# A change to a kernel

A Trainium2 kernel in Tile. Each change is traced through the code before it is run; then its result is given, and at the end why.

## The inputs

From the reference program:

~~~python
kernel_name = 'mk_flamingo_gated_d2_seqx_r8_fbb3c4'
~~~

The reference program's inputs, by name, type and shape:

~~~text
x: float32 [16, 128, 256]
ctx_2048: float32 [16, 128, 256]
g_xattn: float32 [2]
g_ffn: float32 [2]
L0_ffn_W_syn: float32 [1024, 256]
L0_ffn_b_syn: float32 [1024]
L0_ffn_W_out: float32 [256, 1024]
L0_ffn_b_out: float32 [256]
L0_ffn_gamma: float32 [256]
L0_ffn_beta: float32 [256]
L1_xattn_ssm_kernel: float32 [16, 256]
L1_xattn_D: float32 [16]
L1_ffn_gate_w: float32 [64, 256]
L1_ffn_w_gate_up: float32 [64, 352, 256]
L1_ffn_w_down: float32 [64, 256, 176]
L1_ffn_ws_gate_up: float32 [704, 256]
L1_ffn_ws_down: float32 [256, 352]
~~~

## The kernel

This version passes the check below. Parts that the changes do not touch are left out, as marked.

~~~python
from contextlib import ExitStack
import concourse.bass as bass
import concourse.tile as tile
from concourse import mybir
from concourse.masks import make_identity
from concourse._compat import with_exitstack
FP = mybir.dt.float32
AF = mybir.ActivationFunctionType
ALU = mybir.AluOpType
AX = mybir.AxisListType
PSUM = bass.MemoryType.PSUM
DRAM = bass.MemoryType.DRAM
P = 128
B, S, D = 16, 128, 256
GB = 4
NG = B // GB
GT = GB * S
NC = D // P
N_SYN = 1024
NSC = N_SYN // P
TOP_SYN = max(1, int(N_SYN * (1.0 - 0.9)))
H, HD = 16, 8
E, TOP_K, FFN = 64, 6, 176
SHARED = 2 * FFN
ROUTED_CH = E * FFN // P
MOE_CH = ROUTED_CH + -(-SHARED // P)
W_COLS = 3 * D
EPS = 1e-5
ROUND = 12582912.0
LOWEST = -3.0e38
def bcast(ap, axis, n):
    out = ap.unsqueeze(axis)
    shape = list(out.shape)
    shape[axis] = n
    return out.to_broadcast(shape)
CAP = 256
SEG = 384
OVER = 4
ROW = D + E + 1
DUMP = B * S
N_ACC = 4
CLOSED = 48
ALL = B * S + P
NT = B * S // P
FA = 112
FB = FFN - FA
SYNC = mybir.DependencyInfo(mybir.DependencyClass.Sync, mybir.DependencyReason.DATA)
I32 = mybir.dt.int32
GU = 4 * FFN
AHEAD = 3
PAIR = 2
GROUPS = ((0, 1), (2, 3), (4, 5), (6,), (7,))
AIM = 94.0
Z_GUESS = 1.27
GAINS = (200.0, 250.0, 300.0)
MB_TIME = 3.4
LANDING = 2.0
HOP = 0.1
TABLE = 1.3
LATE_STORE = 1.5
LATE_SHARED = 1.0
# ... lines 62 to 80 left out
):
    nc = tc.nc
    const = ctx.enter_context(tc.tile_pool(name="const", bufs=1))
    grp = ctx.enter_context(tc.tile_pool(name="grp", bufs=2))
    one = ctx.enter_context(tc.tile_pool(name="one", bufs=1))
    work = ctx.enter_context(tc.tile_pool(name="work", bufs=2))
    small = ctx.enter_context(tc.tile_pool(name="small", bufs=4))
    wts = ctx.enter_context(tc.tile_pool(name="wts", bufs=4))
    moe = ctx.enter_context(tc.tile_pool(name="moe", bufs=3))
    dram = ctx.enter_context(tc.tile_pool(name="dram", bufs=2, space=DRAM))
    ps_a = ctx.enter_context(tc.tile_pool(name="ps_a", bufs=2, space=PSUM))
    ps_m = ctx.enter_context(tc.tile_pool(name="ps_m", bufs=2, space=PSUM))
    ps_o = ctx.enter_context(tc.tile_pool(name="ps_o", bufs=1, space=PSUM))
    def psum(name):
        return ps_a.tile([P, 512], FP, tag="ps", name=name)
    def load_group(g):
        xs = one.tile([P, GB, D], FP, tag="xs", name=f"xs_{g}")
        cs = one.tile([P, GB, D], FP, tag="cs", name=f"cs_{g}")
        b0 = g * GB
        nc.sync.dma_start(xs, x[b0 : b0 + GB].rearrange("b s d -> s b d"))
        nc.sync.dma_start(cs, cx[b0 : b0 + GB].rearrange("b s d -> s b d"))
        return xs, cs
    first = load_group(0)
    ident = const.tile([P, P], FP, name="ident")
    make_identity(nc, ident)
    flip = const.tile([P, P], FP, name="flip")
# ... lines 107 to 116 left out
    ones = const.tile([P, P], FP, name="ones")
    nc.vector.memset(ones, 1.0)
    eps = const.tile([P, 1], FP, name="eps")
    nc.vector.memset(eps, EPS)
    gates = const.tile([P, 4], FP, name="gates")
    nc.sync.dma_start(gates[:, 0:2], g_xattn.partition_broadcast(P))
    nc.sync.dma_start(gates[:, 2:4], g_ffn.partition_broadcast(P))
    tg = const.tile([P, 4], FP, name="tg")
    nc.scalar.activation(tg, gates, AF.Tanh)
    tg_attn0, tg_attn1 = tg[:, 0:1], tg[:, 1:2]
    tg_ffn0, tg_ffn1 = tg[:, 2:3], tg[:, 3:4]
    ws = const.tile([P, NC, N_SYN], FP, name="ws")
    wo = const.tile([P, NSC, D], FP, name="wo")
    bs_b = const.tile([P, N_SYN], FP, name="bs_b")
    bo_b = const.tile([P, D], FP, name="bo_b")
    gam_b = const.tile([P, D], FP, name="gam_b")
    bet_b = const.tile([P, D], FP, name="bet_b")
    gate_w = const.tile([P, NC, E], FP, name="gate_w")
    toe = const.tile([P, H, 2, P], FP, name="toe")
    cd_b = const.tile([P, H], FP, name="cd_b")
    raw = one.tile([P, 2 * NC * N_SYN + H * 2 * P], FP, tag="kv", name="raw")
# ... lines 138 to 144 left out
    nc.scalar.dma_start(bo_b, b_out.partition_broadcast(P))
    nc.scalar.dma_start(gam_b, gamma.partition_broadcast(P))
    nc.scalar.dma_start(bet_b, beta.partition_broadcast(P))
    nc.scalar.dma_start(gate_w, gate_t.rearrange("(c p) e -> p c e", p=P))
    nc.scalar.dma_start(cd_b, conv_d.partition_broadcast(P))
    nc.sync.dma_start(
        hankel,
        bass.AP(
# ... lines 153 to 157 left out
    sums = const.tile([P, 2], FP, name="sums")
# ... lines 159 to 164 left out
    scale = const.tile([P, 2], FP, name="scale")
    nc.vector.tensor_scalar_mul(scale, tot[:, :2], 1.0 / (N_SYN * D))
    inv = const.tile([P, 2], FP, name="inv")
# ... lines 168 to 171 left out
    ):
# ... lines 173 to 176 left out
        eng.tensor_tensor(q, q, w_raw, ALU.add)
    nc.vector.tensor_scalar_mul(gam_b, gam_b, tg_ffn0)
    nc.vector.tensor_scalar_mul(bet_b, bet_b, tg_ffn0)
    for h0 in range(0, H, 2):
        pt = psum(f"pt_{h0}")
# ... lines 182 to 195 left out
    def norm_scales(src, tag):
        st = small.tile([P, GB, 6], FP, tag="st", name=f"st_{tag}")
        mv = small.tile([P, GB, 2], FP, tag="mv", name=f"mv_{tag}")
        for j in range(GB):
            nc.vector.bn_stats(st[:, j, :], src[:, j, :])
        for j in range(GB):
            nc.vector.bn_aggr(mv[:, j, :], st[:, j, :])
        rs = small.tile([P, GB], FP, tag="rs", name=f"rs_{tag}")
        nc.scalar.activation(rs, mv[:, :, 1], AF.Sqrt, bias=eps)
        nc.vector.reciprocal(rs, rs)
        return mv, rs
    def layernorm(src, tag):
        mv, rs = norm_scales(src, tag)
        y = work.tile([P, GB, D], FP, tag="ln", name=f"ln_{tag}")
        for j in range(GB):
            nc.vector.tensor_scalar(
                y[:, j, :], src[:, j, :], mv[:, j, 0:1], rs[:, j : j + 1],
                ALU.subtract, ALU.mult,
            )
        return y
    def transposed(src, name):
        pt = psum(name)
        for c in range(NC):
            nc.tensor.transpose(
                pt[:, c * P : (c + 1) * P], src[:, c * P : (c + 1) * P], ident
            )
        return pt[:, : NC * P].rearrange("p (c t) -> p c t", c=NC)
    def before_moe(g, loaded, result):
        xs, cs = loaded
        ctx_t = one.tile([P, NC, GB, S], FP, tag="ctx_t", name=f"ctx_t_{g}")
        q1 = layernorm(xs, f"q_{g}")
        x1 = one.tile([P, GB, D], FP, tag="x1", name=f"x1_{g}")
        yield
        for j in range(GB):
# ... lines 230 to 240 left out
            nmax = small.tile([P, NC], FP, tag="nmax", name=f"nmax_{g}_{j}")
            nc.vector.tensor_reduce(nmax, psc, AX.X, ALU.max)
            nc.vector.tensor_scalar_mul(nmax, nmax, -(D**-0.5))
            ex = work.tile([P, NC, D], FP, tag="ex", name=f"ex_{g}_{j}")
            den = small.tile([P, NC], FP, tag="den", name=f"den_{g}_{j}")
# ... lines 246 to 255 left out
            vt = work.tile([P, NC, S], FP, tag="vt", name=f"vt_{g}_{j}")
            nc.vector.tensor_tensor(
                vt, ctx_t[:, :, j, :], bcast(den, 2, S), ALU.mult
            )
            po = psum(f"pao_{g}_{j}")
# ... lines 261 to 270 left out
        yn = one.tile([P, GB, D], FP, tag="yn", name=f"yn_{g}")
        for j in range(GB):
            pt = transposed(h1[:, j, :], f"pht_{g}_{j}")
            h1t = work.tile([P, NC, S], FP, tag="h1t", name=f"h1t_{g}_{j}")
            nc.scalar.copy(h1t, pt)
            z = work.tile([P, N_SYN], FP, tag="z", name=f"z_{g}_{j}")
# ... lines 277 to 289 left out
            hb = work.tile([P, D], FP, tag="hb", name=f"hb_{g}_{j}")
            nc.gpsimd.tensor_tensor(hb, h1[:, j, :], bo_b, ALU.add)
            yield
            rest = work.tile([P, N_SYN], FP, tag="rest", name=f"rest_{g}_{j}")
            src, left = z, TOP_SYN
            while True:
                m8 = small.tile([P, 8], FP, tag="m8", name=f"m8_{g}_{j}_{left}")
# ... lines 297 to 302 left out
            thr = small.tile([P, 1], FP, tag="thr", name=f"thr_{g}_{j}")
            nc.vector.tensor_scalar_max(thr, m8[:, left - 1 : left], 0.0)
            hid = work.tile([P, N_SYN], FP, tag="rest", name=f"hid_{g}_{j}")
            nc.vector.scalar_tensor_tensor(hid, z, thr, z, ALU.is_ge, ALU.mult)
            hid_t = work.tile([P, NSC, P], FP, tag="hid_t", name=f"hid_t_{g}_{j}")
# ... lines 308 to 333 left out
        q3t = one.tile([P, NC, GB, S], FP, tag="q3t", name=f"q3t_{g}")
# ... lines 335 to 338 left out
        kv = one.tile([P, NC, H, GB, HD * HD], FP, tag="kv", name=f"kv_{g}")
# ... lines 340 to 349 left out
        o3t = one.tile([P, NC, GB, S], FP, tag="yn", name=f"o3t_{g}")
        for h in range(H):
# ... lines 352 to 357 left out
            pr = work.tile([P, NC * GB, HD, HD], FP, tag="pr", name=f"pr_{g}_{h}")
# ... lines 359 to 372 left out
        x3 = grp.tile([P, GB, D], FP, tag="x3", name=f"x3_{g}")
# ... lines 374 to 382 left out
        h4t = grp.tile([P, NC, GT], FP, tag="h4t", name=f"h4t_{g}")
        comb_t = one.tile([E, GT], FP, tag="comb_t", name=f"comb_t_{g}")
        yield
        for j in range(GB):
# ... lines 387 to 394 left out
            nm = small.tile([P, 1], FP, tag="nm", name=f"nm_{g}_{j}")
            nc.vector.tensor_reduce(nm, pl[:, :E], AX.X, ALU.max, negate=True)
            sc2 = work.tile([P, E + 2], FP, tag="sc", name=f"sc_{g}_{j}")
            nc.gpsimd.memset(sc2[:, E:], -2.0)
            sc = sc2[:, :E]
            sd = small.tile([P, 1], FP, tag="sd", name=f"sd_{g}_{j}")
# ... lines 401 to 403 left out
            t8 = small.tile([P, 8], FP, tag="t8", name=f"t8_{g}_{j}")
            nc.vector.max(t8, sc)
            tsum = small.tile([P, 1], FP, tag="tsum", name=f"tsum_{g}_{j}")
# ... lines 407 to 410 left out
            mk = work.tile([P, E + 2], FP, tag="mk", name=f"mk_{g}_{j}")
            nc.vector.match_replace(mk, t8, sc2, -1.0)
            cb = work.tile([P, E], FP, tag="cb", name=f"cb_{g}_{j}")
# ... lines 414 to 419 left out
        comb_d = dram.tile([E, GT], FP, tag="comb_d", name=f"comb_d_{g}")
        nc.sync.dma_start(comb_d, comb_t)
        result[g] = (x3, h4t, comb_d)
    def experts(g, x3, h4t, comb_d):
        acc = [ps_o.tile([P, GT], FP, tag=f"acc{c}", name=f"acc{c}_{g}") for c in range(NC)]
        def down(ch, w, act):
            for c in range(NC):
                nc.tensor.matmul(
                    acc[c],
                    w[:, 2 * D + c * P : 2 * D + (c + 1) * P],
                    act,
                    start=(ch == 0),
                    stop=(ch == MOE_CH - 1),
                )
        last = None
        for ch in range(MOE_CH):
            w = wts.tile([P, W_COLS], FP, tag="w", name=f"w_{g}_{ch}")
            nc.sync.dma_start(w, moe_w[ch])
            routed = ch < ROUTED_CH
            if routed:
                cw = wts.tile([P, GT], FP, tag="cw", name=f"cw_{g}_{ch}")
                f = ch * P
                while f < (ch + 1) * P:
                    e = f // FFN
                    n = min((e + 1) * FFN, (ch + 1) * P) - f
                    r = f - ch * P
                    nc.sync.dma_start(
                        cw[r : r + n, :], comb_d[e : e + 1, :].to_broadcast([n, GT])
                    )
                    f += n
            pg = ps_m.tile([P, GT], FP, tag="pg", name=f"pg_{g}_{ch}")
            pu = ps_m.tile([P, GT], FP, tag="pu", name=f"pu_{g}_{ch}")
# ... lines 452 to 461 left out
            act = moe.tile([P, GT], FP, tag="act", name=f"act_{g}_{ch}")
            sg = moe.tile([P, GT], FP, tag="sg", name=f"sg_{g}_{ch}")
# ... lines 464 to 472 left out
        acc_s = one.tile([P, NC, GT], FP, tag="acc_s", name=f"acc_s_{g}")
        nc.scalar.copy(acc_s[:, 0, :], acc[0])
        nc.vector.tensor_copy(acc_s[:, 1, :], acc[1])
        res = one.tile([P, GB, D], FP, tag="res", name=f"res_{g}")
        for j in range(GB):
# ... lines 478 to 484 left out
            )
        nc.sync.dma_start(
            out[g * GB : (g + 1) * GB].rearrange("b s d -> s b d"), res
        )
# ... lines 489 to 502 left out
def flamingo_gated_kernel(ctx: ExitStack, tc: tile.TileContext, *args):
    flag = fast_path(tc, *args)
    with tc.If(flag != 0):
        general_path(tc, *args)
class Made:
    def __init__(self, ap, ready=True, at=0.0):
        self.ap, self.ready, self.w, self.r = ap, ready, at, at
class Ring:
    def __init__(self, name, aps):
        self.name, self.free, self.turn = name, [Made(ap) for ap in aps], 0
    def put(self, made):
        self.free.append(made)
    def can(self, turn=None):
        return bool(self.free) and turn in (None, self.turn)
    def get(self):
        self.turn += 1
        first = min(self.free, key=lambda m: max(m.w, m.r))
        self.free.remove(first)
        return first
def issue(gens):
# ... lines 523 to 525 left out
        def __init__(self, gen, rank, parent=None):
            self.gen, self.rank, self.parent, self.left = gen, rank, parent, 0
            self.step(None)
        def step(self, value):
            try:
                self.next = self.gen.send(value)
            except StopIteration:
                self.next = ("end",)
    live = [Stream(gen, i) for i, gen in enumerate(gens)]
    def settle():
        moved = True
        while moved:
            moved = False
            for s in sorted(live, key=lambda s: s.rank):
                kind = s.next[0]
                if kind == "get" and s.next[1].can(*s.next[2:]):
                    s.step(s.next[1].get())
                elif kind == "wait" and all(m.ready for m in s.next[1]):
                    s.step(None)
                elif kind == "join":
# ... lines 546 to 558 left out
    def start_of(s):
        _, engine, cost, _, reads, writes, extra, _ = s.next
        t = free[engine]
        for m in reads:
            t = max(t, m.w + HOP)
        for m in writes:
            t = max(t, m.w + HOP, m.r + HOP)
        if engine == "ACT" and isinstance(extra, str) and extra != table[0]:
            t += TABLE
        return t
# ... lines 569 to 610 left out
):
    nc = tc.nc
    dram = ctx.enter_context(tc.tile_pool(name="f_dram", bufs=1, space=DRAM))
    keep = ctx.enter_context(tc.tile_pool(name="f_keep", bufs=1))
    slots_d = dram.tile([(E + 1) * SEG, ROW], FP, name="slots_d")
    acc_d = [dram.tile([ALL, D], FP, name=f"acc{k}_d") for k in range(N_ACC)]
    flag_d = dram.tile([1, 1], I32, name="flag_d")
    by_expert = [dram.tile([P, GU], FP, name=f"we_{e}") for e in range(E)]
    ident = keep.tile([P, P], FP, name="ident")
    make_identity(nc, ident)
    blank = keep.tile([P, ROW], FP, name="blank")
    nc.gpsimd.memset(blank, 0.0)
    nc.gpsimd.iota(
        blank[:, D + E :].bitcast(I32), pattern=[[0, 1]], base=DUMP, channel_multiplier=1
    )
    fills = []
    def clear():
        slots_by_tile = slots_d.rearrange("(t p) r -> p t r", p=P)
        n_fill = (E + 1) * SEG // P
        for t0 in range(0, n_fill, 65):
            n = min(65, n_fill - t0)
            fills.append(
                nc.sync.dma_start(slots_by_tile[:, t0 : t0 + n, :], bcast(blank, 1, n))
            )
        for k in range(N_ACC):
            nc.sync.dma_start(
                acc_d[k].rearrange("(t p) d -> p t d", p=P), bcast(blank[:, :D], 1, ALL // P)
            )
    def lay_out():
        for e in range(E):
            we = by_expert[e]
            for f0, n_f in ((0, FA), (FA, FB)):
                done = 0
                while done < n_f:
# ... lines 645 to 647 left out
                    if f0 == 0:
                        to = we[:, : 4 * FA].rearrange("p (k u) -> p k u", k=4)
                        nc.sync.dma_start(
                            to[:, :, done : done + n],
                            src.rearrange("p k c u -> p (k c) u")[:, :, r : r + n],
                        )
                    else:
                        to = we[:, 4 * FA :].rearrange("p (c k u) -> p c k u", c=NC, k=2)
                        for c in range(NC):
                            nc.sync.dma_start(
                                to[:, c, :, done : done + n], src[:, :, c, r : r + n]
                            )
                    done += n
    scatters = []
    marks = keep.tile([P, E], FP, name="marks")
    first_slot = keep.tile([P, E], FP, name="first_slot")
# ... lines 664 to 667 left out
    gates = keep.tile([P, 4], FP, name="gates")
    tg = keep.tile([P, 4], FP, name="tg")
    xs_all = [keep.tile([P, PAIR, D], FP, name=f"xs{i}") for i in range(NT // PAIR)]
    worst = keep.tile([P, PAIR], FP, name="worst")
    nc.vector.memset(worst, 0.0)
    ones = keep.tile([P, P], FP, name="ones")
    nc.vector.memset(ones, 1.0)
    last = ctx.enter_context(tc.tile_pool(name="f_last", bufs=1))
    with ExitStack() as front:
        const = front.enter_context(tc.tile_pool(name="f_const", bufs=1))
        ps_a = front.enter_context(tc.tile_pool(name="f_ps", bufs=1, space=PSUM))
        def sb(name, shape, dtype=FP, pool=const):
            return pool.tile(shape, dtype, name=name)
        def ring(name, n, shape, dtype=FP, pool=const):
            return Ring(name, [sb(f"{name}{i}", shape, dtype, pool) for i in range(n)])
        eps = sb("eps", [P, 1], pool=last)
        nc.vector.memset(eps, EPS)
        tg_attn0, tg_attn1 = tg[:, 0:1], tg[:, 1:2]
        tg_ffn0, tg_ffn1 = tg[:, 2:3], tg[:, 3:4]
        flip = sb("flip", [P, P])
        before = sb("before", [P, P], pool=last)
# ... lines 689 to 691 left out
        bo_b = sb("bo_b", [P, D])
        gam_b = sb("gam_b", [P, D])
        bet_b = sb("bet_b", [P, D])
        gate_w = sb("gate_w", [P, NC, E], pool=last)
# ... lines 696 to 698 left out
        guess = sb("guess", [P, 1])
        step = sb("step", [P, len(GAINS)])
        start = sb("start", [P, len(GAINS)])
        ranks = sb("ranks", [P, 2 * 8])
        nc.gpsimd.iota(
# ... lines 704 to 740 left out
        banks = Ring("bank", [ps_a.tile([P, 512], FP, name=f"bank{i}") for i in range(8)])
        xs_r = Ring("xs", xs_all)
        cs_r = ring("cs", 3, [P, PAIR, D])
        turned_r = ring("turned", 8, [P, NC, GB, S], pool=last)
        ctx_n, q3t_n = Ring("ctx_n", [None] * 3), Ring("q3t_n", [None] * 2)
# ... lines 746 to 748 left out
        ht_r = ring("ht", 3, [P, NC, S])
        h1_r = ring("h1", 4, [P, PAIR, D])
        z_r = Ring("z", [])
        hid_r = Ring("hid", [])
# ... lines 753 to 761 left out
        shw = sb("shw", [P, n_sh, W_COLS], pool=last)
        n_of = [len(pairs) * PAIR for pairs in GROUPS]
        group_of = {p: g for g, pairs in enumerate(GROUPS) for p in pairs}
        last_g = len(GROUPS) - 1
        def view(made, g):
            n = NC * n_of[g] * S
            return made.ap.rearrange("p c b s -> p (c b s)")[:, :n].rearrange(
                "p (c b s) -> p c b s", c=NC, s=S
            )
        def op(engine, cost, fn, reads=(), writes=(), table=None, late=0.0):
            return ("op", engine, cost, fn, reads, writes, table, late)
        def later(what, late):
            return what[:7] + (late,)
        def dve(n, fn, reads=(), writes=(), unit=1.1e-3):
            return op("DVE", 0.14 + n * unit, fn, reads, writes)
        def act(n, fn, reads=(), writes=(), table=None, total=False):
            return op("ACT", 0.22 + n * 0.9e-3 + 0.2 * total, fn, reads, writes, table)
        def pool(n, fn, reads=(), writes=()):
            return op("POOL", 0.1 + n * 2.2e-3, fn, reads, writes)
        def pe(n, fn, reads=(), writes=()):
            return op("PE", 0.02 + n * 1.7e-3, fn, reads, writes)
        def pe_turn(fn, reads=(), writes=()):
            return op("PE", 0.12, fn, reads, writes)
        def load(to, what, mb, made, queue=None):
            q = queue or nc.sync
            return op(
                "ACT" if queue else "SP", 0.1, lambda: q.dma_start(to, what), (),
                [made], ("dma", MB_TIME * mb),
            )
        done = {}
        def event(key):
            return done.setdefault(key, Made(None, False))
        xs_of, cs_of = {}, {}
        def load_pair(p, queue=None):
            xs, cs = (yield ("get", xs_r, p)), (yield ("get", cs_r, p))
            rows = slice(p * PAIR, (p + 1) * PAIR)
            yield load(xs.ap, x[rows].rearrange("b s d -> s b d"), 0.25, xs, queue)
            yield load(cs.ap, cx[rows].rearrange("b s d -> s b d"), 0.25, cs, queue)
            xs_of[p], cs_of[p] = xs, cs
            event(("loaded", p)).ready = True
        def loads():
            yield from load_pair(0)
# ... lines 804 to 807 left out
            yield load(wo_raw, w_out_t.rearrange("(c p) d -> p c d", p=P), 1, raw_w[1])
            yield load(bs_b, b_syn.partition_broadcast(P), 0.5, raw_t[0])
            yield from load_pair(2)
            for made, (to, what, mb) in zip(raw_t[1:], (
                (bo_b, b_out.partition_broadcast(P), 0.1),
                (gam_b, gamma.partition_broadcast(P), 0.1),
                (bet_b, beta.partition_broadcast(P), 0.1),
                (cd_b, conv_d.partition_broadcast(P), 0),
# ... lines 816 to 830 left out
        def later_loads():
            for p in range(3, NT // PAIR):
                yield from load_pair(p, nc.scalar)
        coming = lambda n: [Made(None, False) for _ in range(n)]
        raw_w, raw_t, late_w = coming(2), coming(6), coming(2)
        w_ready, (gates_m, tg_m) = coming(2), coming(2)
        def setup():
            V, A = nc.vector, nc.scalar
            yield ("wait", [event(("loaded", 0))])
            yield act(4, lambda: A.activation(tg, gates, AF.Tanh), [gates_m], [tg_m], "exp")
            yield from ternary(0, ws_raw, ws)
            sq = by_row[0]
# ... lines 843 to 850 left out
                )
            yield act(
                N_SYN,
                lambda: A.activation(
                    sq, bs_b, AF.Square, scale=P**-0.5, accum_out=moments[:, 2:3]
                ),
                raw_t, [s], None, True,
            )
            yield act(
                N_SYN,
                lambda: A.activation(sq, bs_b, AF.Copy, scale=1.0 / P, accum_out=moments[:, 3:4]),
                raw_t, [s], None, True,
            )
            b = yield ("get", banks)
            yield pe(4, lambda: nc.tensor.matmul(b.ap[:, :4], ones, moments), [s], [b])
            yield dve(
                3, lambda: V.tensor_reduce(spread, b.ap[:, 0:3], AX.X, ALU.add), [b], [s]
            )
# ... lines 869 to 882 left out
            )
            for k, gain in enumerate(GAINS):
                yield dve(
                    1,
# ... lines 887 to 895 left out
            )
            event("set up").ready = True
        def ternary(i, w_raw, q):
            V, m = nc.vector, Made(None)
# ... lines 900 to 923 left out
        def setup_2():
            V, A = nc.vector, nc.scalar
            yield ("wait", [event("set up")])
            yield from ternary(1, wo_raw, wo)
            s = Made(None)
            for i in range(4):
                (z_r if i < 3 else hid_r).put(Made(by_row[i], True, w_ready[1].w))
            yield dve(D, lambda: V.tensor_scalar_mul(gam_b, gam_b, tg_ffn0), raw_t + [tg_m], [s])
            yield dve(D, lambda: V.tensor_scalar_mul(bet_b, bet_b, tg_ffn0), [s], [s])
            for h0 in range(0, H, 2):
                b = yield ("get", banks)
                yield pe(
                    512,
                    lambda: nc.tensor.matmul(
                        b.ap, flip, hankel[:, h0 : h0 + 2, :].rearrange("p h c -> p (h c)")
                    ),
                    raw_t, [b],
                )
                yield act(
                    512,
                    lambda: A.copy(toe[:, h0 : h0 + 2].rearrange("p h k l -> p (h k l)"), b.ap),
                    [b], [s],
                )
# ... lines 947 to 956 left out
            for i in range(4, 8):
                (z_r if i < 6 else hid_r if i < 7 else rest_r).put(Made(by_row[i], True, s.w))
            event("toe").w, event("toe").ready = s.w, True
        def norm(srcs, sm, reads):
            n = len(srcs)
# ... lines 962 to 964 left out
            V = nc.vector
# ... lines 966 to 979 left out
        def normed(to, src, rs, nb, j, reads, writes):
            return act(
                D + 150,
                lambda: nc.scalar.activation(
                    to, src, AF.Identity, scale=rs[:, j : j + 1], bias=nb[:, j : j + 1]
                ),
                reads, writes,
            )
# ... lines 988 to 1003 left out
        def attention(p, j, xs, cs, q1, ctx):
            g = group_of[p]
            jj = (p - GROUPS[g][0]) * PAIR + j
            turned_ctx = view(ctx, g)[:, :, jj, :]
            yield from transposed(cs.ap[:, j, :], cs, turned_ctx, ctx)
# ... lines 1009 to 1058 left out
            yield dve(
# ... lines 1060 to 1062 left out
                ),
                [b, tg_m], [xs],
            )
            banks.put(b)
# ... lines 1067 to 1094 left out
        def thresholds(zs, sm, marked):
            V, G, n = nc.vector, nc.gpsimd, PAIR
            cut = lambda k: sm.ap[:, n * k : n * (k + 1)]
            at, seen_n, ahead, low, rank, thr, far, off = (cut(k) for k in range(8))
# ... lines 1099 to 1101 left out
            yield pool(2, lambda: G.tensor_copy(at, guess.to_broadcast([P, n])), [], [sm])
            for k in range(len(GAINS) + 1):
                seen = yield ("get", seen_r)
                for j in range(n):
# ... lines 1106 to 1114 left out
                if k == 0:
                    fn = lambda: V.tensor_scalar(
                        at, seen_n, step[:, 0:1], start[:, 0:1], ALU.mult, ALU.add
                    )
                elif k < len(GAINS):
                    fn = lambda: V.scalar_tensor_tensor(
                        at, seen_n, step[:, k : k + 1], ahead, ALU.mult, ALU.add
# ... lines 1122 to 1126 left out
                yield dve(2, fn, [sw], [sm])
                if k + 1 < len(GAINS):
                    yield dve(
                        2,
                        lambda: V.tensor_scalar(ahead, at, start[:, k + 1 : k + 2], None, ALU.add),
                        [], [],
                    )
                elif k + 1 == len(GAINS):
                    yield dve(2, lambda: V.tensor_scalar_mul(low, at, -1.0), [], [])
            rests = []
# ... lines 1137 to 1226 left out
        def pair(p):
            yield ("wait", [event(("loaded", p))])
            xs, cs = xs_of[p], cs_of[p]
            both = range(PAIR)
# ... lines 1231 to 1233 left out
            if p == GROUPS[g][0]:
                permit = yield ("get", ctx_n, g)
                ctx_of[g] = (yield ("get", turned_r)), permit
                event(("ctx", g)).ready = True
            yield ("wait", [event(("ctx", g))])
            ctx, _ = ctx_of[g]
            heads = []
# ... lines 1241 to 1254 left out
            for j in both:
                zs.append((yield ("get", z_r)))
            yield ("wait", [event("set up")])
            yield ("join", [synapses(j, h1, zs[j]) for j in both])
            for j in both:
# ... lines 1260 to 1268 left out
            def answer(j):
                yield ("wait", [marked[j]])
                yield from answers(j, h1, marked[j].ap)
            yield ("join", [thresholds(zs, sm, marked)] + [answer(j) for j in both])
# ... lines 1273 to 1283 left out
            if p == GROUPS[g][0]:
                permit = yield ("get", q3t_n, g)
                q3t_of[g] = (yield ("get", turned_r)), permit
                event(("q3t", g)).ready = True
            yield ("wait", [event(("q3t", g))])
            q3t, _ = q3t_of[g]
            for j in both:
# ... lines 1291 to 1299 left out
        def products():
            for g, pairs in enumerate(GROUPS):
                yield ("wait", [event(("turned", p)) for p in pairs])
                yield from products_of(g)
        def pairs_of(kv, g):
            n = NC * 4 * n_of[g] * HD * HD
            return kv.ap.rearrange("p c h b k -> p (c h b k)")[:, :n].rearrange(
                "p (c h b k) -> p c h b k", c=NC, h=4, k=HD * HD
            )
        def products_of(g):
            ctx, permit = ctx_of[g]
            for h0 in range(0, H, 4):
                kv = yield ("get", kv_r)
                for c in range(NC):
                    for j in range(n_of[g]):
# ... lines 1315 to 1317 left out
                        yield pool(
                            D,
                            lambda: nc.gpsimd.tensor_tensor(
# ... lines 1321 to 1323 left out
                                bcast(heads, 3, HD),
                                bcast(heads, 2, HD),
                                ALU.mult,
                            ),
                            [ctx], [kv],
                        )
                kv_of[g, h0] = kv
                event(("kv", g, h0)).ready = True
            turned_r.put(ctx)
            ctx_n.put(permit)
        def head(g, h, kv, q3t, o3t):
# ... lines 1335 to 1350 left out
            yield dve(
                2 * half,
                lambda: nc.vector.tensor_tensor(
                    pr.ap[:, : NC * n],
                    b.ap[:, : 2 * half].rearrange("p (r k i) -> p r k i", i=HD, k=HD),
                    bcast(qh, 2, HD),
                    ALU.mult,
                ),
# ... lines 1359 to 1372 left out
        def group(g):
            yield ("wait", [event(("queries", p)) for p in GROUPS[g]] + [event("toe")])
            (q3t, permit), o3t = q3t_of[g], (yield ("get", turned_r))
            for h0 in range(0, H, 4):
                yield ("wait", [event(("kv", g, h0))])
                kv = kv_of[g, h0]
                def heads(hs):
                    for h in hs:
                        yield from head(g, h, kv, q3t, o3t)
# ... lines 1382 to 1384 left out
            q3t_n.put(permit)
            x_of = lambda j: (xs_of[GROUPS[g][j // PAIR]], j % PAIR)
            for j in range(n_of[g]):
                xs, i = x_of(j)
# ... lines 1389 to 1407 left out
        def routing(g, x_of):
            V, A = nc.vector, nc.scalar
            sm, h4t = (yield ("get", small_r)), (yield ("get", turned_r))
            n = n_of[g]
            srcs = [x_of(j)[0].ap[:, x_of(j)[1], :] for j in range(n)]
            rs, nb = yield from norm(srcs, sm, [x_of(j)[0] for j in range(0, n, PAIR)])
            rows = []
            for j in range(n):
# ... lines 1416 to 1418 left out
                yield pool(
                    1,
                    lambda: nc.gpsimd.iota(
                        row.ap[:, D + E :].bitcast(I32), pattern=[[0, 1]],
                        base=(GROUPS[g][0] * PAIR + j) * P, channel_multiplier=1,
                    ),
                    [], [row],
# ... lines 1426 to 1429 left out
            h4t_of[g] = h4t
            event(("h4t", g)).ready = True
            yield from route(g, sm, h4t, rows)
        def route(g, sm, h4t, rows):
            V, A = nc.vector, nc.scalar
# ... lines 1435 to 1465 left out
            yield dve(
                n * E,
                lambda: V.tensor_tensor(sc[:, :, :E], sc[:, :, :E], bcast(sd, 2, E), ALU.mult),
                [sm], [rt],
            )
# ... lines 1471 to 1536 left out
            def store(j, k):
# ... lines 1538 to 1547 left out
                for fill in fills:
                    tc.add_manual_dep(put.ins, fill.ins.name, SYNC, reason="filled before")
# ... lines 1550 to 1553 left out
                        "POOL", 1.3, lambda: store(j, k), [at, rows[j]], [rows[j]],
                        late=0.0 if g == last_g else LATE_STORE,
                    )
                row_r.put(rows[j])
            at_r.put(at)
        def shared():
            yield ("wait", [event(("queries", NT // PAIR - 1))])
            for g in range(len(GROUPS)):
                yield ("wait", [event(("h4t", g))])
                inner, value = shared_of(g), None
                while True:
                    try:
                        what = inner.send(value)
                    except StopIteration:
                        break
                    value = yield (later(what, LATE_SHARED) if what[0] == "op" else what)
        def shared_of(g):
            h4t, x_of = h4t_of[g], lambda j: (xs_of[GROUPS[g][j // PAIR]], j % PAIR)
            n_t = n_of[g] * S
            held = [(yield ("get", z_r))]
            held.append((yield ("get", z_r)))
            acts = [
                (held[k // 2], held[k // 2].ap[:, (k % 2) * n_t : (k % 2 + 1) * n_t])
                for k in range(n_sh)
            ]
            turned_x = view(h4t, g)
            for ch in range(n_sh):
                pg, pu = (yield ("get", banks)), (yield ("get", banks))
                for k, b in enumerate((pg, pu)):
                    for c in range(NC):
                        yield pe(
                            n_t,
                            lambda: nc.tensor.matmul(
                                b.ap[:, :n_t], shw[:, ch, k * D + c * P : k * D + (c + 1) * P],
                                turned_x[:, c].rearrange("p b s -> p (b s)"),
                                start=(c == 0), stop=(c == NC - 1),
                            ),
                            [h4t] + late_w, [b],
                        )
                a, a_ap = acts[ch]
                yield act(
                    n_t, lambda: nc.scalar.activation(a_ap, pg.ap[:, :n_t], AF.Silu), [pg], [a],
                    "silu",
                )
                yield dve(
                    n_t, lambda: nc.vector.tensor_tensor(a_ap, pu.ap[:, :n_t], a_ap, ALU.mult),
                    [pu], [a],
                )
                banks.put(pg)
                banks.put(pu)
            for j in range(n_of[g]):
                b = yield ("get", banks)
                for ch in range(n_sh):
                    yield pe(
                        D,
                        lambda: nc.tensor.matmul(
                            b.ap[:, :D], acts[ch][1][:, j * S : (j + 1) * S],
                            shw[:, ch, 2 * D :], start=(ch == 0), stop=(ch == n_sh - 1),
                        ),
                        [acts[ch][0]], [b],
                    )
                xs, i = x_of(j)
                yield dve(
                    D,
                    lambda: nc.vector.scalar_tensor_tensor(
                        xs.ap[:, i, :], b.ap[:, :D], tg_ffn1, xs.ap[:, i, :],
                        ALU.mult, ALU.add,
                    ),
                    [b], [xs],
                )
                banks.put(b)
            for a in held:
                z_r.put(a)
            turned_r.put(h4t)
# ... lines 1628 to 1634 left out
    wts = ctx.enter_context(tc.tile_pool(name="f_wts", bufs=4))
    moe = ctx.enter_context(tc.tile_pool(name="f_moe", bufs=4))
    xt_p = ctx.enter_context(tc.tile_pool(name="f_xt", bufs=2 * AHEAD))
    fin = ctx.enter_context(tc.tile_pool(name="f_fin", bufs=6))
    ov = ctx.enter_context(tc.tile_pool(name="f_ov", bufs=1))
    ps_x = ctx.enter_context(tc.tile_pool(name="f_psx", bufs=2, space=PSUM))
    ps_g = ctx.enter_context(tc.tile_pool(name="f_psg", bufs=2, space=PSUM))
    wbs = [ov.tile([P, D], FP, name=f"wb{i}") for i in range(AHEAD + 2)]
    sbs = [ov.tile([P, CAP], FP, name=f"sb{i}") for i in range(4)]
    for t in wbs + sbs:
        nc.gpsimd.memset(t[FB:], 0.0)
    pn = ps_x.tile([P, 512], FP, tag="pt", name="pn")
    nc.tensor.matmul(pn[:, :E], ones, marks, start=True, stop=True)
    count = ov.tile([P, E], FP, name="count")
    nc.vector.tensor_tensor(count, pn[:, :E], first_slot, ALU.subtract)
    nc.vector.tensor_scalar_add(count, count, 1.0)
    top = ov.tile([P, 1], FP, name="top")
    nc.vector.tensor_reduce(top, count, AX.X, ALU.max)
    number = ov.tile([P, E], FP, name="number")
# ... lines 1654 to 1657 left out
    down_from = ov.tile([P, E], FP, name="down_from")
    nc.vector.tensor_scalar(down_from, number, -1.0, float(E), ALU.mult, ALU.add)
    over = ov.tile([P, E], FP, name="over")
    nc.vector.scalar_tensor_tensor(over, count, float(CAP), down_from, ALU.is_gt, ALU.mult)
    o8 = ov.tile([P, 8], FP, name="o8")
    nc.vector.max(o8, over)
    missed = ov.tile([P, PAIR], FP, name="missed")
    nc.vector.tensor_scalar(missed, worst, 7.0, None, ALU.is_gt)
    pw = ps_x.tile([P, 512], FP, tag="pt", name="pw")
    nc.tensor.matmul(pw[:, :PAIR], ones, missed, start=True, stop=True)
    bad = ov.tile([P, 3], FP, name="bad")
    nc.vector.tensor_reduce(bad[:, 2:3], pw[:, :PAIR], AX.X, ALU.max)
    nc.vector.tensor_scalar(bad[:, 0:1], top, float(SEG), None, ALU.is_gt)
    nc.vector.tensor_scalar(bad[:, 1:2], o8[:, OVER : OVER + 1], 0.0, None, ALU.is_gt)
    bad_i = ov.tile([P, 1], I32, name="bad_i")
    nc.vector.tensor_scalar(bad[:, 2:3], bad[:, 2:3], 0.5, None, ALU.is_gt)
    nc.vector.tensor_reduce(bad_i, bad, AX.X, ALU.max)
    nc.sync.dma_start(flag_d, bad_i[0:1, :])
    who = ov.tile([P, OVER], FP, name="who")
    nc.vector.tensor_scalar(who, o8[:, :OVER], -1.0, float(E), ALU.mult, ALU.add)
    part = ov.tile([P, 1], FP, name="part")
# ... lines 1679 to 1682 left out
    over_row = ov.tile([P, OVER], I32, name="over_row")
    f_row = ov.tile([P, OVER], FP, name="f_row")
    nc.vector.tensor_scalar(f_row, who, float(SEG), float(CAP), ALU.mult, ALU.add)
    nc.vector.tensor_scalar(over_row, f_row, part, None, ALU.add)
    chunk = ov.tile([P, OVER], FP, name="chunk")
    nc.vector.tensor_scalar(chunk, who, FFN / P, 0.4375, ALU.mult, ALU.subtract)
    nc.vector.tensor_scalar(chunk, chunk, ROUND, ROUND, ALU.add, ALU.subtract)
    unit = ov.tile([P, OVER, 3], FP, name="unit")
# ... lines 1691 to 1695 left out
    w_row = ov.tile([P, OVER * 3], I32, name="w_row")
    nc.vector.tensor_copy(w_row, unit.rearrange("p j i -> p (j i)"))
    f_first = ov.tile([P, OVER], FP, name="f_first")
    nc.vector.tensor_scalar_mul(f_first, who, float(FFN))
    nc.vector.tensor_tensor(unit, unit, bcast(f_first, 2, 3), ALU.subtract)
    own = ov.tile([P, OVER, 3], FP, name="own")
    nc.vector.tensor_scalar(own, unit, 0.0, None, ALU.is_ge)
# ... lines 1703 to 1705 left out
    def add_rows(y, where):
        k = n_added[0] % open_accs[0]
        n_added[0] += 1
        nc.gpsimd.indirect_dma_start(
            out=acc_d[k],
            out_offset=bass.IndirectOffsetOnAxis(ap=where, axis=0),
            in_=y,
            in_offset=None,
            bounds_check=ALL - 1,
            oob_is_err=True,
            compute_op=ALU.add,
        )
    def load_weights(e):
        gu = wts.tile([P, GU], FP, tag="gu", name=f"gu_{e}")
        wa = wts.tile([FA, D], FP, tag="wa", name=f"wa_{e}")
        wb = wbs[e % len(wbs)]
        rows = moe_rows[e * FFN : (e + 1) * FFN, 2 * D :]
        nc.sync.dma_start(gu, by_expert[e])
        nc.sync.dma_start(wa, rows[:FA])
        (nc.gpsimd if e < AHEAD else nc.sync).dma_start(wb[:FB], rows[FA:])
        return gu, wa, wb
    def gathered(name, shape, tag, src, where, after=()):
        got = ov.tile(shape, FP, tag=tag, name=name)
# ... lines 1729 to 1736 left out
        for put in after:
            tc.add_manual_dep(ins.ins, put.ins.name, SYNC, reason="rows before")
        return got
    def load_slots(e):
        xt = xt_p.tile([P, 2, ROW], FP, tag="xt", name=f"xt_{e}")
        got = nc.sync.dma_start(
            xt, slots_d[e * SEG : e * SEG + CAP, :].rearrange("(t p) r -> p t r", p=P)
        )
        if e < AHEAD:
            for put in scatters:
                tc.add_manual_dep(got.ins, put.ins.name, SYNC, reason="rows before")
        return xt
    def turned(e, xt):
        pt = ps_x.tile([P, NC, 2, P], FP, tag="pt", name=f"pxt_{e}")
        for c in range(NC):
            for t in range(2):
                nc.tensor.transpose(pt[:, c, t, :], xt[:, t, c * P : (c + 1) * P], ident)
        xe = moe.tile([P, NC, CAP], FP, tag="xe", name=f"xe_{e}")
        nc.vector.tensor_copy(xe, pt.rearrange("p c t s -> p c (t s)"))
        return xe
    def expert(e, xt, xe, gu, wa, wb):
        pg = ps_g.tile([P, 2, CAP], FP, tag="pg", name=f"epg_{e}")
# ... lines 1759 to 1767 left out
        pq = ps_g.tile([P, CAP], FP, tag="pq", name=f"epq_{e}")
# ... lines 1769 to 1776 left out
        sa = moe.tile([FA, CAP], FP, tag="sa", name=f"sa_{e}")
# ... lines 1778 to 1782 left out
        def down():
            py = ps_x.tile([P, 2, D], FP, tag="py", name=f"epy_{e}")
            ys = moe.tile([P, 2, D], FP, tag="ys", name=f"ys_{e}")
            for t in range(2):
                at = slice(t * P, (t + 1) * P)
                nc.tensor.matmul(py[:, t, :], sa[:, at], wa, start=True, stop=False)
                nc.tensor.matmul(py[:, t, :], sb[:, at], wb, start=False, stop=True)
                nc.scalar.activation(
                    ys[:, t, :], py[:, t, :], AF.Copy, scale=xt[:, t, D + e : D + e + 1]
                )
            for t in range(2):
                add_rows(ys[:, t, :], xt[:, t, D + E :].bitcast(I32))
        return down
    def overflow_load(j):
        xo = gathered(f"xo_{j}", [P, ROW], f"xo{j}", slots_d, over_row[:, j : j + 1], scatters)
        wo3 = [
            gathered(
                f"wo_{j}_{i}", [P, W_COLS], f"wo{i}", moe_rows, w_row[:, 3 * j + i : 3 * j + i + 1]
            )
            for i in range(3)
        ]
        return xo, wo3
    def overflow(j, xo, wo3):
        pick = ov.tile([P, E], FP, tag="pick", name=f"pick_{j}")
        wj = ov.tile([P, 1], FP, tag="wj", name=f"wj_{j}")
# ... lines 1808 to 1811 left out
        pt = ps_x.tile([P, 512], FP, tag="pt", name=f"oxt_{j}")
        for c in range(NC):
            nc.tensor.transpose(pt[:, c * P : (c + 1) * P], xo[:, c * P : (c + 1) * P], ident)
        xe = moe.tile([P, NC, P], FP, tag="xe", name=f"oxe_{j}")
        nc.vector.tensor_copy(xe, pt[:, : NC * P].rearrange("p (c t) -> p c t", c=NC))
        acts = []
        for i in range(3):
            pg = ps_g.tile([P, 2, P], FP, tag="pg", name=f"opg_{j}_{i}")
# ... lines 1820 to 1826 left out
            act = ov.tile([P, P], FP, tag=f"oact{i}", name=f"oact_{j}_{i}")
# ... lines 1828 to 1832 left out
        py = ps_x.tile([P, 2, D], FP, tag="py", name=f"opy_{j}")
# ... lines 1834 to 1837 left out
        ys = moe.tile([P, 2, D], FP, tag="ys", name=f"oys_{j}")
        nc.scalar.activation(ys[:, 0, :], py[:, 0, :], AF.Copy, scale=wj)
        add_rows(ys[:, 0, :], xo[:, D + E :].bitcast(I32))
    def fold(p, k):
        a = fin.tile([P, PAIR, D], FP, tag="fin", name=f"fin{k}_{p}")
        rows = slice(p * PAIR * P, (p + 1) * PAIR * P)
        nc.sync.dma_start(a, acc_d[k][rows, :].rearrange("(t p) d -> p t d", p=P))
        nc.vector.tensor_tensor(xs_all[p], xs_all[p], a, ALU.add)
# ... lines 1846 to 1873 left out
        t0 = p * PAIR
# ... lines 1875 to 1878 left out
_OUTS = [((16, 128, 256), 'float32')]
# ... lines 1880 to 1884 left out
    def hidden_units(routed, shared):
        rows = np.concatenate([routed.reshape(-1, D), shared, np.zeros((pad, D), routed.dtype)])
        return rows.reshape(MOE_CH, P, D)
# ... lines 1888 to 1910 left out
def kernel(**inputs):
# ... lines 1912 to 1918 left out
    for name, a in _laid_out(**inputs).items():
        a = _np.ascontiguousarray(a)
        arrays[f"in_{name}_dram"] = a
        args.append(nc.dram_tensor(f"in_{name}_dram", a.shape, _mybir.dt.from_np(a.dtype), kind="ExternalInput").ap())
    for i, (shape, dtype) in enumerate(_OUTS):
        dt = _mybir.dt.from_np(_np.dtype(dtype))
        args.append(nc.dram_tensor(f"out_{i}_dram", shape, dt, kind="ExternalOutput").ap())
# ... lines 1926 to 1931 left out
~~~

## The check

Each version is built for the chip and then run in the instruction-level simulator with its race detector on. The run must end, and the outputs must be finite and agree with the reference within bounds. A version can fail by a data race, a semaphore race, a deadlock, NaN or inf, wrong values, a read of memory that it has not written, or a refusal by the build. The simulator fills memory that was never written with NaN and refuses most reads of bytes that still belong to an earlier tile. Tile gives a tile its slot at its first write; tiles of one tag take their slots in the order in which the code first writes them, while other ready work may be reordered; a deadlock over slots is found when the kernel is built. The race detector takes semaphore waits and drains, with what follows from them, as order. Queue order serves between TensorE's matmuls and transposes, except in the row-tile case below; on another engine it does not order a compute instruction's write after an earlier compute instruction's read, whatever the distance. It also counts as data races, when nothing orders them, two engines on one PSUM bank and 32-partition quadrant, reads included; two matmuls from different row tiles of one tiling mode into one bank and quadrant; and two Pool instructions in which different Q7 cores both read or both write the same 16 partitions, the cores being counted from each operand's start partition. A wait on an engine's compute instruction covers its earlier compute instructions. Most reads of SBUF or PSUM bytes last written under another tensor's name are refused, padding included.

## Change 1, to the kernel above

~~~diff
--- before.py
+++ after.py
@@ -52,7 +52,7 @@
 GROUPS = ((0, 1), (2, 3), (4, 5), (6,), (7,))
 AIM = 94.0
 Z_GUESS = 1.27
-GAINS = (200.0, 250.0, 300.0)
+GAINS = (200.0, 250.0, 300.0, 400.0)
 MB_TIME = 3.4
 LANDING = 2.0
 HOP = 0.1
@@ -630,7 +630,7 @@
         for t0 in range(0, n_fill, 65):
             n = min(65, n_fill - t0)
             fills.append(
-                nc.sync.dma_start(slots_by_tile[:, t0 : t0 + n, :], bcast(blank, 1, n))
+                nc.sync.dma_start(slots_by_tile[:, t0 : t0 + n, D + E :], bcast(blank[:, D + E :], 1, n))
             )
         for k in range(N_ACC):
             nc.sync.dma_start(
@@ -854,12 +854,12 @@
                 lambda: A.activation(
                     sq, bs_b, AF.Square, scale=P**-0.5, accum_out=moments[:, 2:3]
                 ),
-                raw_t, [s], None, True,
+                raw_t[:1], [s], None, True,
             )
             yield act(
                 N_SYN,
                 lambda: A.activation(sq, bs_b, AF.Copy, scale=1.0 / P, accum_out=moments[:, 3:4]),
-                raw_t, [s], None, True,
+                raw_t[:1], [s], None, True,
             )
             b = yield ("get", banks)
             yield pe(4, lambda: nc.tensor.matmul(b.ap[:, :4], ones, moments), [s], [b])
@@ -928,7 +928,7 @@
             s = Made(None)
             for i in range(4):
                 (z_r if i < 3 else hid_r).put(Made(by_row[i], True, w_ready[1].w))
-            yield dve(D, lambda: V.tensor_scalar_mul(gam_b, gam_b, tg_ffn0), raw_t + [tg_m], [s])
+            yield dve(D, lambda: V.tensor_scalar_mul(gam_b, gam_b, tg_ffn0), raw_t[1:4] + [tg_m], [s])
             yield dve(D, lambda: V.tensor_scalar_mul(bet_b, bet_b, tg_ffn0), [s], [s])
             for h0 in range(0, H, 2):
                 b = yield ("get", banks)
@@ -937,7 +937,7 @@
                     lambda: nc.tensor.matmul(
                         b.ap, flip, hankel[:, h0 : h0 + 2, :].rearrange("p h c -> p (h c)")
                     ),
-                    raw_t, [b],
+                    raw_t[4:], [b],
                 )
                 yield act(
                     512,
@@ -1557,7 +1557,6 @@
                 row_r.put(rows[j])
             at_r.put(at)
         def shared():
-            yield ("wait", [event(("queries", NT // PAIR - 1))])
             for g in range(len(GROUPS)):
                 yield ("wait", [event(("h4t", g))])
                 inner, value = shared_of(g), None
~~~

### Trace

**Step 1. The hunks in order.**
- (a) `GAINS` goes from three to four entries. It sizes `step` and `start` as `[P, len(GAINS)]` and sets the trip counts in `setup` and `thresholds`.
- (b) `fills` now writes only `slots_by_tile[:, t0 : t0 + n, D + E :]` of the DRAM tile `slots_d`, from `blank[:, D + E :]`.
- (c) The two `bs_b` activations list `raw_t[:1]` instead of `raw_t` for the issue planner.
- (d) The `gam_b` scaling lists `raw_t[1:4]`.
- (e) The `flip` by `hankel` matmul lists `raw_t[4:]`.
- (f) `shared` loses its wait on the event `("queries", NT // PAIR - 1)`.

**Step 2. Hunk (a), the extra gain.** `step` and `start` grow from 12 to 16 bytes per partition, so a space sum is not needed. The loop `for k in range(len(GAINS) + 1)` now has k = 0..4.
- k = 0 uses `step[:, 0:1], start[:, 0:1]` and then prepares `ahead` from `start[:, 1:2]`.
- k = 2 uses `step[:, 2:3]`, and since 3 < 4 it prepares `ahead` from `start[:, 3:4]`.
- k = 3 is still `k < len(GAINS)`, uses `step[:, 3:4]`, and since 4 == 4 computes `low`.
- k = 4 takes the left-out branch.

Does anything fill column 3? `for k, gain in enumerate(GAINS)` in `setup` writes by k. Its body is partly left out, but the trip count follows the tuple. Whether 400 moves the count nearer to `AIM` depends on left-out lines. A `worst` above 7 raises `bad[:, 2:3]`, and the `flag` leads to `general_path`. No index leaves its tile.

**Step 3. Hunk (b), shape and legality.** ROW = 256 + 64 + 1 = 321 and D + E = 320, so the slice is one fp32 column. `n_fill` = 65·384/128 = 195, and t0 = 0, 65, 130 each take n = 65. The destination is [128, 65, 1] and the source `bcast(blank[:, 320:], 1, 65)` is [128, 65, 1], so they agree. The source repeats, which the Trainium skill's DMA page allows for a source. With 128 partitions over 16 engines each gets 8·65 = 520 short runs, well below 65,535. The DMA is slow for its bytes but legal. The manual dependencies from each `put` to every `fill` still stand, so the fill and the scatter stay ordered on the index column.

**Step 4. Hunk (b), who writes columns 0..319?** Before the change, `clear` wrote zeros to all 321 columns of every slot row. After it, columns 0..319 of `slots_d` are written only by the scatters in `store`. The body of `store` is partly left out, but it places token rows at assigned slots, `put` after `fill`.

The question is whether every row read later has been scattered to. Assignments number B·S·TOP_K = 16·128·6 = 12288. The reader in `load_slots` is `slots_d[e * SEG : e * SEG + CAP, :]` for each expert, 256 rows each:
- e = 0 reads rows 0..255.
- e = 31 reads rows 11904..12159.
- e = 63 reads rows 24192..24447.

In these windows 64·256 = 16384 rows are read. Even if every assignment fell inside those windows, at least 16384 − 12288 = 4096 rows are read without a scatter. This holds for any input and any schedule, since it is a count. The mean load is 192 per expert, leaving about 64 empty rows in each window.

**Step 5. Following an empty row.** `slots_d` is a DRAM tile of the kernel, not an input, and no other printed line fills it. The simulator fills never-written memory with NaN, so columns 0..319 of such a slot in `slots_d` hold NaN, while column 320 holds DUMP + p.

Could that NaN, once loaded, stay harmless because the row is dumped?
- `turned` runs `nc.tensor.transpose(pt[:, c, t, :], xt[:, t, ...], ident)`. By the Trainium skill's TensorE page this is `in.T @ identity`. If the simulator computes it as products, one NaN slot gives NaN·0 = NaN for every slot of the 128, valid ones included. If it passes data through, NaN stays in that slot's column.
- In the second case the gate, up and down matmuls keep slots apart: `sa[:, at]` is the stationary operand, so row s of `py` depends on slot s only.
- `ys` is then NaN times a NaN scale, and `add_rows` adds it to row DUMP + p of `acc_d[k]`. `fold` reads rows below 2048 only, so that part would not reach `out`.

So the output may or may not be touched. On either path NaN is read from `slots_d`. The zero in the blank columns was what made the empty rows finite; the dump index guards only the destination of the sum. NaN on the way is therefore certain.

**Step 6. Alternative names for the same fault.** The bytes are also a read of memory never written. The stated behaviour for such memory is a NaN fill, while outright refusal is stated for bytes of an earlier tile. `slots_d` comes from a `bufs=1` pool under its own name, so no earlier tile is shown there. The visible symptom is NaN.

**Step 7. Hunks (c), (d), (e).** The zip over `raw_t[1:]` gives index 1 `bo_b`, 2 `gam_b`, 3 `bet_b`, 4 `cd_b`; index 0 is `bs_b`. The fifth load is left out; `hankel` fits it. The activations read only `bs_b`, so `raw_t[:1]` covers them. `raw_t[1:4]` covers `gam_b` and `bet_b`. `raw_t[4:]` covers `cd_b` and the remaining load. These lists steer issue order; Tile derives the semaphores from the actual accesses.

One side effect is that "set up" no longer implies that the `bo_b` load was issued. Its reader is in left-out lines, so this stays open without a finding.

**Step 8. Hunk (f).** `shared` now starts as soon as `("h4t", 0)` is ready, while pairs still use `z_r`. `z_r` receives three plus two buffers; `shared` takes two and a pair takes two. With 2 + 2 held, one remains. A stall needs five holders of one each; `h1_r` has four entries, so four pairs plus `shared` could form that only if the gets interleave singly. `settle` is partly left out, so the interleaving cannot be followed, and no deadlock is shown. The reads of `shw` rest on `late_w`, whose readiness handling in `issue` is left out. The residual update of `xs` comes after `routing` has read it, because `("h4t", g)` is raised late in `routing`.

**Step 9. Weighing.** The certain fault is step 4 with step 5: at least 4096 slot rows are loaded with 320 unwritten columns each, on every schedule. The ring pressure of step 8 and the unseen `bo_b` order are only possibilities. The forecast is that the run meets NaN when the experts read the empty slots, with a smaller chance that it is reported as a read of unwritten memory.

Verdict before the run: it produces NaN or inf (chance of passing: 8 in 100).

### Result

The version produced NaN or inf.

~~~text
NonfiniteError: slots_d_60 has 7680 nan elements, 9.345794392523365%
~~~

## Why change 1 failed

Another version passed the same check. Against the failing version:

~~~diff
--- before.py
+++ after.py
@@ -630,7 +630,7 @@
         for t0 in range(0, n_fill, 65):
             n = min(65, n_fill - t0)
             fills.append(
-                nc.sync.dma_start(slots_by_tile[:, t0 : t0 + n, D + E :], bcast(blank[:, D + E :], 1, n))
+                nc.sync.dma_start(slots_by_tile[:, t0 : t0 + n, :], bcast(blank, 1, n))
             )
         for k in range(N_ACC):
             nc.sync.dma_start(
~~~

The message counts 7680 NaN elements at 9.3458 %, so 82176 elements were read. That is 256·321, one `load_slots` read of `slots_d[e * SEG : e * SEG + CAP, :]`, and 7680 is 24·320: likely 24 slot rows to which no token was scattered, NaN in the 320 columns before `D + E`. The message does not name the reading line.

The changed fill writes only `slots_by_tile[:, t0 : t0 + n, D + E :]`, the dump index. Columns 0 to 319 of an empty slot then have no writer, and the simulator fills unwritten memory with NaN. With 2048·6 = 12288 assignments and 64·256 = 16384 window rows, at least 4096 rows stay empty. The check's statement about unwritten memory, with the code, decides the case.

The repair's `bcast(blank, 1, n)` over all columns writes zeros there again; it cures the fault rather than hiding it.

On a chip those bytes would be whatever DRAM held. The dump index sends an empty slot's sum to rows from `DUMP` upward, but a stale NaN or inf enters `nc.tensor.transpose(..., ident)` beside valid rows, and whether an fp32 transpose keeps it in its own column is not settled by the Trainium skill. Not run.

The trace in hindsight. One sentence of step 4 is false: before the change `clear` wrote zeros to columns 0 to 319 only, since the `iota` had put the dump index into column 320 of `blank`, as step 5 has it. The count does not rest on that sentence. Step 4 decided it: 16384 rows read against 12288 assignments leaves at least 4096 unfilled, whatever the routing; step 5 followed them to their load. The message fits, with 24·320 = 7680 of 256·321 = 82176. Step 6 is settled: the report is NaN, not a refused read. The passing version keeps the extra gain, the shortened `raw_t` lists and the missing wait in `shared`, so the doubts of steps 2, 7 and 8 did not break this check. Steps 2, 7 and 8 rested partly on left-out lines of `loads`, `setup`, `thresholds`, `synapses`, `issue` and `settle`; step 4 also rested on `store`, and on the left-out calls of `load_slots`.

To carry over. When a change narrows a fill of a scatter buffer, count the rows the readers load against the rows the scatters can write: a dump index guards where an empty row's result goes, not the bytes that are loaded and computed on.
